# A change to a kernel

A Trainium2 kernel in Tile. Each change is traced through the code before it is run; then its result is given, and at the end why.

## The inputs

The reference program's inputs, by name, type and shape:

~~~text
x: float32 [4, 64, 256, 256]
L0_conv_c1_w: float32 [64, 64, 3, 3]
L0_conv_c1_b: float32 [64]
L0_conv_c2_w: float32 [128, 64]
L0_conv_c2_b: float32 [128]
L0_conv_sh_w: float32 [64, 1, 1, 3]
L0_conv_sh_b: float32 [64]
L0_conv_sv_w: float32 [64, 1, 3, 1]
L0_conv_sv_b: float32 [64]
L0_conv_gate_w: float32 [3, 64]
L0_conv_e0_w1: float32 [2, 64]
L0_conv_e0_b1: float32 [2]
L0_conv_e0_w2: float32 [2, 64]
L0_conv_e0_b2: float32 [2]
L0_conv_e0_w3: float32 [64, 2]
L0_conv_e0_b3: float32 [64]
L0_conv_e1_w1: float32 [4, 64]
L0_conv_e1_b1: float32 [4]
L0_conv_e1_w2: float32 [4, 64]
L0_conv_e1_b2: float32 [4]
L0_conv_e1_w3: float32 [64, 4]
L0_conv_e1_b3: float32 [64]
L0_conv_e2_w1: float32 [8, 64]
L0_conv_e2_b1: float32 [8]
L0_conv_e2_w2: float32 [8, 64]
L0_conv_e2_b2: float32 [8]
L0_conv_e2_w3: float32 [64, 8]
L0_conv_e2_b3: float32 [64]
L0_conv_proj_w: float32 [64, 64]
L0_conv_proj_b: float32 [64]
L1_conv_w1: float32 [64, 64, 3, 3]
L1_conv_b1: float32 [64]
L1_conv_gamma1: float32 [64]
L1_conv_beta1: float32 [64]
L1_conv_w2: float32 [64, 64, 3, 3]
L1_conv_b2: float32 [64]
L1_conv_gamma2: float32 [64]
L1_conv_beta2: float32 [64]
~~~

## The kernel

This version passes the check below. Lines that stand in the diff are not repeated here, as marked.

~~~python
# ... lines 1 to 5 stand in the diff
from concourse._compat import with_exitstack
F32 = mybir.dt.float32
F32R = mybir.dt.float32r
AF = mybir.ActivationFunctionType
ALU = mybir.AluOpType
AX = mybir.AxisListType
PSUM = bass.MemoryType.PSUM
DRAM = bass.MemoryType.DRAM
B, C, H, W = 4, 64, 256, 256
P = 128
NPAIR = H // 2
NSKEW = NPAIR + 1
PW = W + 2
# ... lines 19 to 24 stand in the diff
LOWS = (2, 4, 8)
NLOW = sum(LOWS)
GN_EPS = 1e-5
BN_EPS = 1e-5
KEEP = 14
QMAX = 127.0
ROUND = 12582912.0
# ... lines 32 to 38 stand in the diff
    stat = ctx.enter_context(tc.tile_pool(name="stat", bufs=2))
    ring = ctx.enter_context(tc.tile_pool(name="ring", bufs=3))
    psum = ctx.enter_context(tc.tile_pool(name="psum", bufs=1, space=PSUM))
    dram = ctx.enter_context(tc.tile_pool(name="dram", bufs=1, space=DRAM))
    BANKS = {"c": 2, "a": 2, "p": 1, "k": 1, "o": 2}
    def bank(tag, name):
# ... lines 45 to 56 stand in the diff
    def split_tiles(pool, name):
        tiles = [
            [pool.tile([P, CPAIR + 1, PW], F32R, name=f"half_{name}{i}{j}", bufs=1) for j in range(2)]
            for i in range(2)
        ]
        for t in (*tiles[0], *tiles[1]):
            nc.gpsimd.memset(t.bitcast(F32)[:, :, 0 : PW : PW - 1], 0.0)
        return tiles
    halves = split_tiles(layers.enter_context(tc.tile_pool(name="halves1", bufs=1)), "1")
    work = layers.enter_context(tc.tile_pool(name="work", bufs=2))
    def chunk_out(name, tag, bufs):
        return work.tile([P, CPAIR, W], F32, tag=tag, name=name, bufs=bufs)
    low = work.tile([P, NG // 4, GF], F32, name="low", bufs=1)
    plan = defaultdict(list)
    def at(step, order, call, *args):
        plan[step, order].append((call, args))
    eps = const.tile([P, 1], F32, name="eps")
    nc.vector.memset(eps, GN_EPS)
    eps_bn = const.tile([P, 1], F32, name="eps_bn")
    nc.vector.memset(eps_bn, BN_EPS)
    ones = const.tile([P, P], F32, name="ones")
    nc.vector.memset(ones, 1.0)
    zeros = const.tile([P, PW], F32, name="zeros")
    nc.vector.memset(zeros, 0.0)
    m128 = const.tile([P, io["m128"].shape[1]], F32, name="m128")
    def c128(name):
        return m128[:, col128[name][0] : col128[name][1]]
    def conv_weights(w):
# ... lines 85 to 95 stand in the diff
    wq = {n: const.tile([P, 6 * P], F32R, name=f"{n}_q") for n in ("w1", "w2")}
    w_scale = {n: column(f"scale_{n}") for n in ("w1", "w2")}
    sh = c128("sh")
    def weights():
        mset_t = chunk_out("mset", "o", 3)
        mset = flat(mset_t)[:, 0 : io["mset"].shape[1]]
        nc.sync.dma_start(mset, io["mset"])
        m64_t = chunk_out("m64", "o", 3)
        m64 = flat(m64_t)[0:C, 0 : io["m64"].shape[1]]
        nc.sync.dma_start(m64, io["m64"])
        def cset(name):
# ... lines 107 to 114 stand in the diff
        nc.vector.tensor_scalar(tap_bias, sv_sum, sh_bias, c128("sv_b"), ALU.mult, ALU.add)
        for i in range(2):
            nc.vector.tensor_scalar(end[:, i : i + 1], sh[:, 2 * i : 2 * i + 1], c128("c2_ba"), None, ALU.mult)
        nc.vector.tensor_scalar(ends, end, sv_sum, None, ALU.mult)
        nc.vector.tensor_scalar(outer, zeros[:, 0:W], sh_bias, None, ALU.add)
        nc.vector.tensor_tensor(outer[:, 0 : W : W - 1], outer[:, 0 : W : W - 1], end, ALU.subtract)
        nc.vector.tensor_scalar(outer, outer, c128("sv_outer"), None, ALU.mult)
# ... lines 122 to 129 stand in the diff
        ps = bank("o", "ps_pw3")
        nc.tensor.matmul(ps[:, 0, 0:C], c64("w3"), c64("proj_t")[:, 0:C], start=True, stop=True)
        nc.vector.tensor_copy(pw3, ps[:, 0, 0:C])
        ps = bank("o", "ps_pb3")
        nc.tensor.matmul(ps[:, 0, 0:3], c64("proj_t"), c64("b3"), start=True, stop=True)
        nc.vector.tensor_copy(pb3, ps[:, 0, 0:3])
        for name in ("w1", "w2"):
            w = cset(name)
            top = stat.tile([P, 1], F32, tag="s1", name=f"top_{name}")
            nc.vector.tensor_reduce(top, w, AX.X, ALU.max, apply_absolute_value=True)
            top_all = stat.tile([P, 1], F32, tag="s2", name=f"top_all_{name}")
            nc.gpsimd.partition_all_reduce(top_all, top, P, bass_isa.ReduceOp.max)
            scale = w_scale[name]
            nc.vector.tensor_scalar(scale, top_all, 1.0 / QMAX, None, ALU.mult)
            inv = stat.tile([P, 1], F32, tag="s3", name=f"inv_{name}")
            nc.vector.reciprocal(inv, scale)
            nc.vector.tensor_scalar(w, w, inv, ROUND, ALU.mult, ALU.add)
            nc.vector.tensor_scalar(w, w, ROUND, None, ALU.subtract)
            nc.vector.tensor_scalar(wq[name], w, QMAX, -QMAX, ALU.min, ALU.max)
    def combine(mv, n, avg, eps_t, out, name):
        mean = out[:, 0:1]
        ps = bank("k", f"ps_m_{name}")
        nc.tensor.matmul(ps[:, 0, 0:n], avg, mv[:, :, 0], start=True, stop=True)
        nc.vector.tensor_reduce(mean, ps[:, 0, 0:n], AX.X, ALU.add)
        nc.vector.tensor_scalar(mean, mean, 1.0 / n, None, ALU.mult)
        d = stat.tile([P, n], F32, tag="cd", name=f"d_{name}")
        nc.vector.tensor_scalar(d, mv[:, :, 0], mean, None, ALU.subtract)
        nc.vector.tensor_tensor(d, d, d, ALU.mult)
        nc.vector.tensor_tensor(d, d, mv[:, :, 1], ALU.add)
        ps = bank("p", f"ps_v_{name}")
        nc.tensor.matmul(ps[:, 0, 0:n], avg, d, start=True, stop=True)
        var = stat.tile([P, 1], F32, tag="cv", name=f"var_{name}")
        nc.vector.tensor_reduce(var, ps[:, 0, 0:n], AX.X, ALU.add)
        nc.scalar.activation(var, var, AF.Sqrt, bias=eps_t, scale=1.0 / n)
        nc.vector.reciprocal(out[:, 1:2], var)
    def group_norm(st, avg, out, name):
        mv = stat.tile([P, 1, 2], F32, tag="mv", name=f"mv_{name}")
        nc.vector.bn_aggr(mv[:, 0, :], flat(st))
        combine(mv, 1, avg, eps, out, name)
    def convolve(ps, w, tiles, i, n, matrices=(0, 1)):
        w = conv_weights(w)
        terms = [(kx, m, t) for m in matrices for kx in range(3) for t in tiles]
        for j, (kx, m, t) in enumerate(terms):
            nc.tensor.matmul(
                ps[:, 0:n, :],
                w[:, kx, m, :],
                t[:, i + m : i + m + n, kx : kx + W],
                start=(j == 0),
                stop=(j == len(terms) - 1),
            )
    def prepare(halves, y, k, a=0, e=CPAIR + 1):
        upper, lower = (t[:, a:e, 1 : 1 + W] for t in halves[k % 2])
        nc.scalar.activation(upper, y[:, a:e, :], AF.Copy)
        nc.vector.tensor_tensor(lower, y[:, a:e, :], upper.bitcast(F32), ALU.subtract)
    gn1, gn2, c1s, c1_bias = {}, {}, {}, {}
    bn1 = const.tile([P, B, 2], F32, name="bn1")
    bn2 = const.tile([P, B, 2], F32, name="bn2")
    st_x, x_in = {}, {}
    def stats_load(b, k, tag, bufs):
        x_in[b, k] = chunk_out(f"xs_in_{b}_{k}", tag, bufs)
        nc.sync.dma_start(flat(x_in[b, k]), x_s[b][:, k * CPAIR * W : (k + 1) * CPAIR * W])
    def stats_group(b, g):
        if g == 0:
            st_x[b] = stat.tile([P, NG, 6], F32, tag="st_x", name=f"st_x{b}")
        t = x_in[b, g // CG]
        i = g % CG * GP
        nc.vector.bn_stats(st_x[b][:, g, :], t[:, i : i + GP, :])
    def stats_end(b):
        own = stat.tile([P, 2], F32, tag="gx", name=f"gx_{b}")
        group_norm(st_x.pop(b), c128("avgx"), own, f"x{b}")
        gn1[b] = stat.tile([P, 2], F32, tag="gn1", name=f"gn1_{b}")
# ... lines 201 to 300 stand in the diff
            nc.tensor.matmul(
                flat(ps)[32 * q : 32 * q + 32], c128("e_w1"), xss.pop((b, 4 * j + q)), start=True, stop=True
            )
        nc.vector.scalar_tensor_tensor(low[:, j, :], flat(ps), c128("e_b1"), k_sb.pop((b, j)), ALU.add, ALU.mult)
    wm, out_bias, ys, st_y = {}, {}, {}, {}
    def gate(b):
        psum_t = stat.tile([P, 1], F32, tag="s1", name=f"psum_{b}")
        nc.vector.tensor_reduce(psum_t, pooled.pop(b), AX.X, ALU.add)
        spread = stat.tile([P, P], F32, tag="spread", name=f"spread_{b}", bufs=1)
        nc.vector.tensor_scalar(spread, ones, psum_t, 1.0 / (H * W), ALU.mult, ALU.mult)
        ps = bank("o", f"ps_g_{b}")
        nc.tensor.matmul(ps[:, 0, 0:3], spread, c128("gate"), start=True, stop=True)
        lg = stat.tile([P, 3], F32, tag="lg", name=f"lg_{b}")
        nc.vector.tensor_copy(lg, ps[:, 0, 0:3])
        mx = stat.tile([P, 1], F32, tag="s2", name=f"mx_{b}")
        nc.vector.tensor_reduce(mx, lg, AX.X, ALU.max)
        nc.vector.tensor_scalar(lg, lg, mx, None, ALU.subtract)
        g = stat.tile([P, 3], F32, tag="gate", name=f"gate_{b}")
        nc.scalar.activation(g, lg, AF.Exp)
        tot = stat.tile([P, 1], F32, tag="s3", name=f"tot_{b}")
        nc.vector.tensor_reduce(tot, g, AX.X, ALU.add)
        nc.vector.reciprocal(tot, tot)
        nc.vector.tensor_scalar(g, g, tot, None, ALU.mult)
        keep = stat.tile([P, 3], F32, tag="keep", name=f"keep_{b}")
        beat = stat.tile([P, 2], F32, tag="beat", name=f"beat_{b}")
        for e in range(3):
            for n, o in enumerate(j for j in range(3) if j != e):
                nc.vector.tensor_tensor(
                    beat[:, n : n + 1], g[:, o : o + 1], g[:, e : e + 1], ALU.is_ge if o < e else ALU.is_gt
                )
            nc.vector.tensor_tensor(keep[:, e : e + 1], beat[:, 0:1], beat[:, 1:2], ALU.mult)
        nc.vector.tensor_scalar(keep, keep, -1.0, 1.0, ALU.mult, ALU.add)
        nc.vector.tensor_tensor(g, g, keep, ALU.mult)
        wm[b] = stat.tile([P, 2, C], F32, tag="wm", name=f"wm_{b}")
        for par in range(2):
            pick = stat.tile([P, 3], F32, tag="pick", name=f"pick_{b}_{par}")
            nc.vector.tensor_tensor(pick, g, c128(f"of_{par}"), ALU.mult)
            row = stat.tile([P, 1], F32, tag="row", name=f"row_{b}_{par}")
            nc.vector.tensor_reduce(row, pick, AX.X, ALU.add)
            nc.vector.tensor_scalar(wm[b][:, par, :], pw3, row, None, ALU.mult)
        pick = stat.tile([P, 3], F32, tag="pick", name=f"pick_{b}_b")
        nc.vector.tensor_tensor(pick, g, pb3, ALU.mult)
        out_bias[b] = stat.tile([P, 1], F32, tag="ob", name=f"ob_{b}")
        nc.vector.tensor_reduce(out_bias[b], pick, AX.X, ALU.add)
        nc.vector.tensor_tensor(out_bias[b], out_bias[b], c128("proj_b"), ALU.add)
    def out_load(b, k):
        ys[b, k] = chunk_out(f"y_{b}_{k}", "o", 3)
        nc.sync.dma_start(ys[b, k], t1_d[b][:, k * CPAIR : (k + 1) * CPAIR, :])
    def out_groups(b, j):
        if j == 0:
            st_y[b] = stat.tile([P, NG, 6], F32, tag="st_y", name=f"st_y{b}", bufs=1)
        pss = []
        for g in (2 * j, 2 * j + 1):
            q = slice(32 * (g % 4), 32 * (g % 4) + 32)
            ps = bank("o", f"ps_o_{b}_{g}")
# ... lines 356 to 367 stand in the diff
        nc.vector.tensor_scalar(gn2[b][:, 2:3], gn2[b][:, 0:1], gn2[b][:, 1:2], -1.0, ALU.mult, ALU.mult)
    y_in, h_out, st_h = {}, {}, {}
    def conv1_load(b, k):
        y = y_in[b, k] = dense_in(f"yn_{b}_{k}", CPAIR + 1)
        a = 1 if k == 0 else 0
        nc.sync.dma_start(y[:, a : CPAIR + 1, :], y_d[b][:, k * CPAIR + a - 1 : (k + 1) * CPAIR, :])
    def conv1_prepare(b, k):
        y = y_in.pop((b, k))
        a = 1 if k == 0 else 0
        if k == 0:
            nc.gpsimd.memset(y[:, 0, :], 0.0)
        nc.scalar.activation(y[:, a:, :], y[:, a:, :], AF.Identity, bias=gn2[b][:, 2:3], scale=gn2[b][:, 1:2])
        prepare(halves, y, k)
    def conv1(b, s):
        if s == 0:
            st_h[b] = stat.tile([P, NG + 1, 6], F32, tag="st_h", name=f"st_h{b}")
        k, i = s // CG, s % CG * GP
        st = st_h[b]
        ps = bank("ca"[s % 2], f"ps_h_{b}_{s}")
        if s < NG:
            if i == 0:
                h_out[b] = chunk_out(f"h1_{b}_{k}", "s", 2)
            h = h_out[b][:, i : i + GP, :]
            convolve(ps, wq["w1"], halves[k % 2], i, GP)
            nc.scalar.activation(h, ps, AF.Identity, bias=c128("b1"), scale=w_scale["w1"])
            if s == 0:
                nc.vector.bn_stats(st[0:C, NG, :], h[0:C, 0, :])
                nc.vector.bn_stats(st[:, 0, :], h[:, 1, :])
            else:
                nc.vector.bn_stats(st[:, s, :], h)
            if s % CG == CG - 1:
                nc.scalar.dma_start(h1_d[b][:, k * CPAIR : (k + 1) * CPAIR, :], h_out.pop(b))
        else:
            h = stat.tile([P, 1, W], F32, tag="h_end", name=f"h_end_{b}")
            convolve(ps, wq["w1"], halves[(NCH - 1) % 2], CPAIR, 1, (0,))
            nc.scalar.activation(h, ps[:, 0:1, :], AF.Identity, bias=c128("b1"), scale=w_scale["w1"])
            nc.vector.bn_stats(st[C:P, NG, :], h[C:P, 0, :])
            nc.scalar.dma_start(h1_d[b][:, NPAIR:NSKEW, :], h)
            nc.vector.bn_aggr(bn1[:, b, :], flat(st_h.pop(b)))
    for k in range(NCH):
        stats_load(0, k, *(("s", 2), ("o", 3))[k % 2])
        if k == 0:
            nc.sync.dma_start(m128, io["m128"])
        for g in range(k * CG, (k + 1) * CG):
            stats_group(0, g)
    for k in range(2):
        front_load(0, k)
    weights()
# ... lines 416 to 461 stand in the diff
            call(*args)
    def bn_affine(mv, gamma, beta, out, name):
        ms = stat.tile([P, 2], F32, tag="ms", name=f"ms_{name}")
        combine(mv, B, c128("avg2"), eps_bn, ms, name)
        nc.vector.tensor_tensor(out[:, 0:1], ms[:, 1:2], c128(gamma), ALU.mult)
        t = stat.tile([P, 1], F32, tag="s1", name=f"t_{name}")
        nc.vector.tensor_tensor(t, ms[:, 0:1], out[:, 0:1], ALU.mult)
        nc.vector.tensor_tensor(out[:, 1:2], c128(beta), t, ALU.subtract)
    h_in = {}
    chunks = [(b, k) for b in range(B) for k in range(NCH)]
    def conv2_load(i):
        b, k = chunks[i]
        h = h_in[i] = dense_in(f"h_{b}_{k}", CPAIR + 1)
        nc.sync.dma_start(h, h1_d[b][:, k * CPAIR : (k + 1) * CPAIR + 1, :])
    def conv2_prepare(i):
        b, k = chunks[i]
        h = h_in.pop(i)
        cuts = (0, GP + 1, CPAIR + 1) if i == 0 else (0, CPAIR + 1)
        for a, e in zip(cuts, cuts[1:]):
            nc.scalar.activation(h[:, a:e, :], h[:, a:e, :], AF.Relu, bias=ss1[:, 1:2], scale=ss1[:, 0:1])
            if k == 0 and a == 0:
                nc.gpsimd.memset(h[C:P, 0, :], 0.0)
            if k == NCH - 1:
                nc.gpsimd.memset(h[0:C, CPAIR, :], 0.0)
            prepare(halves2, h, k, a, e)
    for i in range(2):
        conv2_load(i)
    ss1 = const.tile([P, 2], F32, name="ss1")
    bn_affine(bn1, "g1", "be1", ss1, "bn1")
    layers.close()
    kept = ctx.enter_context(tc.tile_pool(name="kept", bufs=1, reuse_waits="tile"))
    halves_pool = ExitStack()
    halves2 = split_tiles(
        halves_pool.enter_context(tc.tile_pool(name="halves2", bufs=1, reuse_waits="tile")), "2"
    )
    conv2_prepare(0)
    h2 = {}
    def chunk_h2(b, k):
        h2[b, k] = kept.tile([P, CPAIR, W], F32, tag="h2", name=f"h2_{b}_{k}", bufs=KEEP)
        return h2[b, k]
    for i, (b, k) in enumerate(chunks):
        if k == 0:
            st = stat.tile([P, NG, 6], F32, tag="st_h", name=f"st_h2_{b}")
        h = chunk_h2(b, k)
        for n in range(CG):
            if n == 0 and i + 2 < len(chunks):
                conv2_load(i + 2)
            if n == 0 and i + 1 < len(chunks):
                conv2_prepare(i + 1)
            ps = bank("ca"[n % 2], f"ps_h2_{b}_{k}_{n}")
            convolve(ps, wq["w2"], halves2[k % 2], n * GP, GP)
            o = h[:, n * GP : (n + 1) * GP, :]
            nc.scalar.activation(o, ps, AF.Identity, bias=c128("b2"), scale=w_scale["w2"])
            nc.vector.bn_stats(st[:, k * CG + n, :], o)
        if i < len(chunks) - KEEP:
            nc.scalar.dma_start(h2_d[b][:, k * CPAIR : (k + 1) * CPAIR, :], h)
            del h2[b, k]
        if k == NCH - 1:
            nc.vector.bn_aggr(bn2[:, b, :], flat(st))
    steps = chunks[-KEEP:] + chunks[:-KEEP]
    shift = const.tile([P, B], F32, name="shift")
    ss2 = const.tile([P, 2], F32, name="ss2")
    y_of = {}
    halves_pool.close()
    end = ctx.enter_context(tc.tile_pool(name="end", bufs=2, reuse_waits="tile"))
    AHEAD = 4
    def end_load(i):
        b, k = steps[i]
        if i % 5 < 3:
            y_of[i] = dense_in(f"y_end_{b}_{k}", CPAIR)
        else:
            y_of[i] = end.tile([P, CPAIR, W], F32, tag="y", name=f"y_end_{b}_{k}")
        nc.sync.dma_start(y_of[i], y_d[b][:, k * CPAIR : (k + 1) * CPAIR, :])
    for i in range(AHEAD):
        end_load(i)
    bn_affine(bn2, "g2", "be2", ss2, "bn2")
    for b in range(B):
        nc.vector.tensor_scalar(shift[:, b : b + 1], gn2[b][:, 2:3], ss2[:, 1:2], None, ALU.add)
    for i, (b, k) in enumerate(steps):
        if i + AHEAD < len(steps):
            end_load(i + AHEAD)
        y, h = y_of.pop(i), h2.pop((b, k))
        v = end.tile([P, CPAIR, W], F32, tag="v", name=f"v_{b}_{k}")
        nc.scalar.activation(v, y, AF.Identity, bias=shift[:, b : b + 1], scale=gn2[b][:, 1:2])
        nc.vector.scalar_tensor_tensor(h, h, ss2[:, 0:1], v, ALU.mult, ALU.add)
        nc.vector.scalar_tensor_tensor(h, h, 0.0, y, ALU.max, ALU.add)
        for par in range(2):
            nc.sync.dma_start(out_v[b, par][:, k * CPAIR : (k + 1) * CPAIR, :], h[par * C : (par + 1) * C])
        j = i - 3 + KEEP
        if i >= 3 and j < len(steps):
            b2, k2 = steps[j]
            nc.sync.dma_start(chunk_h2(b2, k2), h2_d[b2][:, k2 * CPAIR : (k2 + 1) * CPAIR, :])
def _packed(parts, rows):
    import numpy as np
    at, cols, n = {}, [], 0
    for name, a in parts.items():
        a = np.asarray(a).reshape(rows, -1)
        at[name] = (n, n + a.shape[1])
        cols.append(a)
        n += a.shape[1]
    return np.ascontiguousarray(np.concatenate(cols, axis=1)), at
def _layout(a):
    import numpy as np
    f = np.float32
    def pair(t, taps):
        z = np.zeros_like(t[..., 0, :])
        return np.concatenate(
            [np.stack([z if k is None else t[..., k, :] for k in outs], -2) for outs in taps]
        )
    N = None
    TO_SKEWED = (((N, 0), (0, 1)), ((1, 2), (2, N)))
    TO_ALIGNED = (((1, 0), (0, N)), ((N, 2), (2, 1)))
    def conv(w, how):
        t = w.transpose(1, 3, 2, 0)
        return np.stack([pair(t, taps) for taps in how], 2)
    def twice(v):
        return np.concatenate([v, v])
    def diagonal(m):
        z = np.zeros_like(m)
        return np.concatenate([np.concatenate([m, z], 1), np.concatenate([z, m], 1)])
    def rank_rows(v):
        v = np.concatenate([v, np.zeros((16 - NLOW, v.shape[1]), f)])
        return np.tile(v, (8, 1))
    e = [{k: np.asarray(a[f"L0_conv_e{i}_{k}"]) for k in ("w1", "b1", "w2", "b2", "w3", "b3")} for i in range(3)]
    l0 = {k[8:]: np.asarray(v) for k, v in a.items() if k.startswith("L0_conv_")}
    l1 = {k[8:]: np.asarray(v) for k, v in a.items() if k.startswith("L1_conv_")}
    w1, w2 = (np.concatenate([x[k] for x in e]) for k in ("w1", "w2"))
    w3 = np.concatenate([x["w3"] for x in e], axis=1)
    low_b1, low_b2 = (np.concatenate([x[k] for x in e])[:, None] for k in ("b1", "b2"))
    sv = l0["sv_w"].reshape(C, 3)
    c2_a = l0["c2_w"][:C].T
    expert = np.repeat(np.arange(3), LOWS)
    of = np.zeros((2, 4, 2, 16, 3), f)
    for par in range(2):
# ... lines 596 to 602 stand in the diff
        "avg2": (chan[:, None] == chan[None]).astype(f) / 2,
        "avgx": (np.arange(P)[:, None] // 4 == np.arange(P)[None] // 4).astype(f) / 4,
        "from_x": (np.arange(P)[:, None] == 2 * chan[None]).astype(f),
        "gate": twice(l0["gate_w"].T),
        "of_0": of[0], "of_1": of[1],
        "sh": twice(l0["sh_w"].reshape(C, 3)),
        "sv": twice(sv), "sv_outer": np.concatenate([sv[:, 0], sv[:, 2]]),
        "e_b1": rank_rows(low_b1), "e_b2": rank_rows(low_b2),
        "c1_b": twice(l0["c1_b"]), "c2_ba": twice(l0["c2_b"][:C]), "sh_b": twice(l0["sh_b"]),
        "sv_b": twice(l0["sv_b"]), "proj_b": twice(l0["proj_b"]),
        "b1": twice(l1["b1"]), "g1": twice(l1["gamma1"]), "be1": twice(l1["beta1"]),
        "b2": twice(l1["b2"]), "g2": twice(l1["gamma2"]), "be2": twice(l1["beta2"]),
# ... lines 615 to 622 stand in the diff
        "c2_bk": l0["c2_b"][C:],
        "w2_t": rank_rows(w2).T,
        "w3": rank_rows(w3.T).T,
        "proj_t": np.tile(l0["proj_w"].T, (1, 2)),
        "b3": np.stack([x["b3"] for x in e], 1),
    }
    return _packed(m128, P), _packed(mset, P), _packed(m64, C)
def kernel(**inputs):
    import numpy as _np
    import concourse.bacc as _bacc
    from concourse.bass_utils import run_bass_kernel_spmd as _run
    (m128, col128), (mset, colset), (m64, col64) = _layout(inputs)
    arrays = {"x": _np.ascontiguousarray(inputs["x"]), "m128": m128, "mset": mset, "m64": m64}
    nc = _bacc.Bacc("TRN2", target_bir_lowering=False, num_devices=1, dynamic_dma_scratch_size=1024)
    io = {n: nc.dram_tensor(f"in_{n}", a.shape, F32, kind="ExternalInput").ap() for n, a in arrays.items()}
    io["out"] = nc.dram_tensor("out_0", (B, C, H, W), F32, kind="ExternalOutput").ap()
    with tile.TileContext(nc) as tc:
        conv_preact_kernel(tc, io, col128, colset, col64)
    r = _run(nc, [{f"in_{n}": a for n, a in arrays.items()}], core_ids=[0])
    return r.results[0]["out_0"]
~~~

## The check

Each version is built for the chip and then run in the instruction-level simulator with its race detector on. The run must end, and the outputs must be finite and agree with the reference within bounds. A version can fail by a data race, a semaphore race, a deadlock, NaN or inf, wrong values, a read of memory that it has not written, or a refusal by the build. The simulator fills memory that was never written with NaN and refuses most reads of bytes that still belong to an earlier tile. Tile gives a tile its slot at its first write; tiles of one tag take their slots in the order in which the code first writes them, while other ready work may be reordered; a deadlock over slots is found when the kernel is built. The race detector takes semaphore waits and drains, with what follows from them, as order. Queue order serves between TensorE's matmuls and transposes, except in the row-tile case below; on another engine it does not order a compute instruction's write after an earlier compute instruction's read, whatever the distance. It also counts as data races, when nothing orders them, two engines on one PSUM bank and 32-partition quadrant, reads included; two matmuls from different row tiles of one tiling mode into one bank and quadrant; and two Pool instructions in which different Q7 cores both read or both write the same 16 partitions, the cores being counted from each operand's start partition. A wait on an engine's compute instruction covers its earlier compute instructions. Most reads of SBUF or PSUM bytes last written under another tensor's name are refused, padding included.

## Change 1, to the kernel above

~~~diff
--- before.py
+++ after.py
@@ -1,5 +1,6 @@
 from collections import defaultdict
 from contextlib import ExitStack
+from itertools import zip_longest
 import concourse.bass as bass
 import concourse.tile as tile
 from concourse import bass_isa, mybir
@@ -19,6 +20,7 @@
 GP = 2
 GF = GP * W
 NG = NPAIR // GP
+NOCT = NG // 2
 CG = 4
 CPAIR = CG * GP
 NCH = NG // CG
@@ -32,7 +34,6 @@
 @with_exitstack
 def conv_preact_kernel(ctx: ExitStack, tc: tile.TileContext, io, col128, colset, col64):
     nc = tc.nc
-    x_v = io["x"].rearrange("b c (r two) w -> b two c r w", two=2)
     x_s = io["x"].rearrange("b c (two r) w -> b (c two) (r w)", two=2)
     out_v = io["out"].rearrange("b c (r two) w -> b two c r w", two=2)
     const = ctx.enter_context(tc.tile_pool(name="const", bufs=1))
@@ -45,12 +46,13 @@
         return psum.tile([P, GP, W], F32, tag=tag, name=name, bufs=BANKS[tag])
     t1_d = [dram.tile([P, NPAIR, W], F32, name=f"t1_d{b}") for b in range(B)]
     y_d = [dram.tile([P, NPAIR, W], F32, name=f"y_d{b}") for b in range(B)]
+    y_v = [t.rearrange("(slot c) (q half) w -> half slot c q w", slot=2, half=2) for t in y_d]
     h1_d = [dram.tile([P, NSKEW, W], F32, name=f"h1_d{b}") for b in range(B)]
     h2_d = [dram.tile([P, NPAIR, W], F32, name=f"h2_d{b}") for b in range(B)]
     def flat(t):
         return t.rearrange("p a b -> p (a b)")
     def chunk_in(name):
-        return ring.tile([P, CPAIR + 1, PW], F32, tag="in", name=name)
+        return ring.tile([P, CPAIR + 2, PW], F32, tag="in", name=name)
     def dense_in(name, n):
         return flat(chunk_in(name))[:, 0 : n * W].rearrange("p (a b) -> p a b", b=W)
     layers = ExitStack()
@@ -85,11 +87,12 @@
         return w.rearrange("p (k m o) -> p k m o", k=3, m=2)
     def column(name, n=1):
         return const.tile([P, n], F32, name=name)
-    av = const.tile([P, 2, P], F32, name="av")
+    av = const.tile([P, 3, C], F32, name="av")
     sv_sum, sh_sum, sh_bias, tap_bias = (column(n) for n in ("sv_sum", "sh_sum", "sh_bias", "tap_bias"))
     end, ends = column("end", 2), column("ends", 2)
     outer = const.tile([P, W], F32, name="outer")
-    wk = const.tile([P, 2, 32], F32, name="wk")
+    wk = const.tile([P, 2, 2, 32], F32, name="wk")
+    both = const.tile([P, P], F32, name="both")
     k_bias = column("k_bias")
     pw3 = const.tile([P, C], F32, name="pw3")
     pb3 = column("pb3", 3)
@@ -107,8 +110,7 @@
             return mset[:, colset[name][0] : colset[name][1]]
         def c64(name):
             return m64[:, col64[name][0] : col64[name][1]]
-        for m in range(2):
-            nc.vector.tensor_tensor(av[:, m, :], cset(f"c2_a{m}"), cset(f"sv_{m}"), ALU.mult)
+        nc.vector.tensor_tensor(flat(av), cset("c2_a"), cset("sv"), ALU.mult)
         nc.vector.tensor_reduce(sv_sum, c128("sv"), AX.X, ALU.add)
         nc.vector.tensor_reduce(sh_sum, sh, AX.X, ALU.add)
         nc.vector.tensor_scalar(sh_bias, sh_sum, c128("c2_ba"), c128("sh_b"), ALU.mult, ALU.add)
@@ -122,8 +124,11 @@
         nc.vector.memset(wk, 0.0)
         ps = bank("k", "ps_wk")
         nc.tensor.matmul(ps[:, 0, 0:NLOW], c64("c2_k"), c64("w2_t")[:, 0:NLOW], start=True, stop=True)
-        nc.vector.tensor_copy(wk[0:C, 0, 0:NLOW], ps[0:C, 0, 0:NLOW])
-        nc.vector.tensor_copy(wk[C:P, 1, 16 : 16 + NLOW], ps[C:P, 0, 0:NLOW])
+        for s in range(2):
+            half = slice(s * C, s * C + C)
+            for i in range(2):
+                nc.vector.tensor_copy(wk[half, s, i, 16 * i : 16 * i + NLOW], ps[half, 0, 0:NLOW])
+        nc.vector.memset(both, 0.0)
         ps = bank("p", "ps_kb")
         nc.tensor.matmul(ps[:, 0, 0:1], c64("w2_t"), c64("c2_bk"), start=True, stop=True)
         nc.vector.tensor_tensor(k_bias, ps[:, 0, 0:1], c128("e_b2"), ALU.add)
@@ -201,100 +206,183 @@
         ps = bank("k", f"ps_gx_{b}")
         nc.tensor.matmul(ps[:, 0, 0:2], c128("from_x"), own, start=True, stop=True)
         nc.vector.tensor_copy(gn1[b], ps[:, 0, 0:2])
-        c1s[b] = stat.tile([P, 6 * P], F32, tag="c1s", name=f"c1s_{b}")
-        nc.vector.tensor_scalar(c1s[b], c128("c1"), gn1[b][:, 1:2], None, ALU.mult)
+        c1s[b] = stat.tile([P, 3, 3, C], F32, tag="c1s", name=f"c1s_{b}")
+        nc.vector.tensor_scalar(
+            c1s[b].rearrange("p a b c -> p (a b c)"), c128("c1"), gn1[b][:, 1:2], None, ALU.mult
+        )
+        for half in (slice(0, C), slice(C, P)):
+            nc.vector.tensor_reduce(both[half, half], c1s[b][half].rearrange("p a b c -> p c (a b)"), AX.X, ALU.add)
         ps = bank("p", f"ps_cb_{b}")
-        for i in range(6):
-            nc.tensor.matmul(
-                ps[:, 0, 0:1], c1s[b][:, i * P : (i + 1) * P], gn1[b][:, 0:1], start=(i == 0), stop=(i == 5)
-            )
+        nc.tensor.matmul(ps[:, 0, 0:1], both, gn1[b][:, 0:1], start=True, stop=True)
         c1_bias[b] = stat.tile([P, 1], F32, tag="c1b", name=f"c1b_{b}")
         nc.vector.tensor_tensor(c1_bias[b], c128("c1_b"), ps[:, 0, 0:1], ALU.subtract)
-    xs_of, hs, xss, k_sb, pooled = {}, {}, {}, {}, {}
+    xs_of, hs, xss, k_sb, pooled, open_c, open_a = {}, {}, {}, {}, {}, {}, {}
+    queued = mybir.DependencyInfo(mybir.DependencyClass.NoSync, mybir.DependencyReason.DATA)
+    finished = mybir.DependencyInfo(mybir.DependencyClass.Sync, mybir.DependencyReason.DATA)
+    tick = column("tick")
+    phase, between, done = [], [], []
+    def depend(ins, others, how):
+        for i in others:
+            tc.add_manual_dep(ins.ins, i.ins.name, how, reason="bank change")
+    def divide(ins):
+        if phase:
+            last = phase.pop()
+            depend(last, phase, queued)
+            phase.clear()
+            depend(ins, [last], queued)
+            done[:] = [nc.gpsimd.memset(tick, 0.0)]
+            depend(done[0], [last], finished)
+        between[:] = [ins]
+    def quarter(ps, out_half, in_half, w, rhs, at_out, **flags):
+        o, i = (slice(h * C, h * C + C) for h in (out_half, in_half))
+        ins = nc.tensor.matmul(ps[o, at_out[0] : at_out[1], :], w[i], rhs[i], **flags)
+        if phase:
+            depend(ins, phase[:1], queued)
+        else:
+            depend(ins, between, queued)
+            depend(ins, done, finished)
+        phase.append(ins)
+    def rounds(*lists):
+        for calls in zip_longest(*lists):
+            for call in calls:
+                if call:
+                    quarter(*call[0], **call[1])
     def front_load(b, k):
         x = xs_of[b, k] = chunk_in(f"x_{b}_{k}")
-        a = 1 if k == 0 else 0
-        for par in range(2):
+        for half, slot, first in ((0, 1, 0), (0, 2, 1), (1, 0, -1), (1, 1, 2)):
+            row, last = 2 * k * CPAIR + first, min(2 * (k + 1) * CPAIR, H - 1)
+            if row < 0:
+                row, slot = row + 4, slot + 2
+            n = (last - row) // 4 + 1
+            if slot == 0 or (half, slot) == (0, 1) or n > CG:
+                n = min(n, CG + 1)
+            else:
+                n = min(n, CG)
             nc.sync.dma_start(
-                x[par * C : (par + 1) * C, a : CPAIR + 1, 1 : 1 + W],
-                x_v[b, par][:, k * CPAIR + a - 1 : (k + 1) * CPAIR, :],
+                x[half * C : half * C + C, slot : slot + 2 * n - 1 : 2, 1 : 1 + W],
+                io["x"][b][:, row : row + 4 * n - 3 : 4, :],
             )
     def front_pad(b, k):
         x, mean = xs_of[b, k], gn1[b][:, 0:1]
-        edges = zeros[:, 0 : 2 * CPAIR + 2].rearrange("p (a b) -> p a b", b=2)
+        edges = zeros[:, 0 : 2 * CPAIR + 4].rearrange("p (a b) -> p a b", b=2)
         nc.gpsimd.tensor_scalar(x[:, :, 0 : PW : PW - 1], edges, mean, None, ALU.add)
         if k == 0:
-            nc.gpsimd.tensor_scalar(x[:, 0, :], zeros, mean, None, ALU.add)
+            nc.gpsimd.tensor_scalar(x[C:P, 0, :], zeros[C:P], mean[C:P], None, ALU.add)
         if k == NCH - 1:
-            last = xs_of[b, "end"] = stat.tile([P, 1, PW], F32, tag="x_end", name=f"x_end_{b}")
-            nc.gpsimd.tensor_scalar(last[:, 0, :], zeros, mean, None, ALU.add)
-    def front_conv(b, s):
-        if s == 0:
+            nc.gpsimd.tensor_scalar(x[0:C, CPAIR + 1, :], zeros[0:C], mean[0:C], None, ALU.add)
+    def conv_tile(b, n, t, in_half, first, last):
+        ps, x = open_c[n, t], xs_of[b, n // 2]
+        base = 4 * (n % 2) + 1
+        if in_half == t:
+            terms = ([(1, base), (2, base + 1)], [(0, base), (1, base + 1)])
+        elif t == 0:
+            terms = ([(0, base - 1)], [(2, base)])
+        else:
+            terms = ([(0, base + 1)], [(2, base + 2)])
+        lists = []
+        for out_half in range(2):
+            calls = [(ky, kx, slot) for ky, slot in terms[out_half] for kx in range(3)]
+            lists.append(
+                [
+                    (
+                        (ps, out_half, in_half, c1s[b][:, ky, kx, :], x[:, slot : slot + 3 : 2, kx : kx + W], (0, GP)),
+                        dict(start=(first and i == 0), stop=(last and i == len(calls) - 1)),
+                    )
+                    for i, (ky, kx, slot) in enumerate(calls)
+                ]
+            )
+        return lists
+    def front_conv_a(b, n):
+        if n == 0:
             pooled[b] = stat.tile([P, NG], F32, tag="pooled", name=f"pooled_{b}")
-        ps = bank("c", f"ps_c_{b}_{s}")
-        if s < NG:
-            n = GP
-            convolve(ps, c1s[b], (xs_of[b, s // CG],), s % CG * GP, n)
-        else:
-            n = 1
-            w = conv_weights(c1s[b])
-            last = (xs_of[b, NCH - 1][:, CPAIR : CPAIR + 1, :], xs_of.pop((b, "end")))
-            for i, (kx, m) in enumerate((kx, m) for kx in range(3) for m in range(2)):
-                nc.tensor.matmul(ps[:, 0:1, :], w[:, kx, m, :], last[m][:, :, kx : kx + W], start=(i == 0), stop=(i == 5))
-        h = hs[b, s] = work.tile([P, GP, W], F32, tag="h", name=f"h_{b}_{s}", bufs=6)
-        nc.scalar.activation(flat(h[:, 0:n, :]), flat(ps[:, 0:n, :]), AF.Gelu, bias=c1_bias[b])
-        if s == 0:
-            nc.gpsimd.memset(h[C:P, 0, :], 0.0)
-        if s == NG:
-            nc.gpsimd.memset(h[0:C, 0, :], 0.0)
-    def front_taps(b, g):
-        ps = bank("a", f"ps_a_{b}_{g}")
-        h, after = hs[b, g], hs[b, g + 1]
-        nc.tensor.matmul(flat(ps), av[:, 0, :], flat(h), start=True, stop=False)
-        nc.tensor.matmul(ps[:, 0, :], av[:, 1, :], h[:, 1, :], start=False, stop=False)
-        nc.tensor.matmul(ps[:, 1, :], av[:, 1, :], after[:, 0, :], start=False, stop=True)
-        t = work.tile([P, GP, W], F32, tag="t", name=f"t_{b}_{g}")
-        nc.scalar.activation(flat(t), flat(ps), AF.Identity, bias=tap_bias, scale=sh[:, 1:2])
-        nc.vector.scalar_tensor_tensor(
-            t[:, :, 1:W], ps[:, :, 0 : W - 1], sh[:, 0:1], t[:, :, 1:W], ALU.mult, ALU.add
-        )
-        nc.vector.scalar_tensor_tensor(
-            t[:, :, 0 : W - 1], ps[:, :, 1:W], sh[:, 2:3], t[:, :, 0 : W - 1], ALU.mult, ALU.add
-        )
-        nc.vector.tensor_tensor(
-            t[:, :, 0 : W : W - 1],
-            t[:, :, 0 : W : W - 1],
-            ends.unsqueeze(1).to_broadcast([P, GP, 2]),
-            ALU.subtract,
-        )
-        if g == 0:
-            nc.vector.tensor_tensor(t[0:C, 0, :], t[0:C, 0, :], outer[0:C], ALU.subtract)
-        if g == NG - 1:
-            nc.vector.tensor_tensor(t[C:P, 1, :], t[C:P, 1, :], outer[C:P], ALU.subtract)
-        xss[b, g] = work.tile([P, GF], F32, tag="xs", name=f"xs_{b}_{g}", bufs=5)
-        nc.scalar.activation(xss[b, g], flat(t), AF.Gelu, accum_out=pooled[b][:, g : g + 1])
+        for t in range(2):
+            open_c[n, t] = bank("c", f"ps_c_{b}_{n}_{t}")
+        rounds(*conv_tile(b, n, 0, 0, True, False), *conv_tile(b, n, 1, 1, True, False))
+    def front_conv_b(b, n):
+        rounds(*conv_tile(b, n, 1, 0, False, True), *conv_tile(b, n, 0, 1, False, True))
+        for t in range(2):
+            h = hs[b, n, t] = work.tile([P, GP, W], F32, tag=f"h{t}", name=f"h_{b}_{n}_{t}", bufs=5)
+            nc.scalar.activation(flat(h), flat(open_c.pop((n, t))), AF.Gelu, bias=c1_bias[b])
+    def taps_lists(b, n, slot, in_half, first, last):
+        ps = open_a[n, slot]
+        own = [(hs[b, n, t], (0, GP), 0) for t in range(2)]
+        above = [(hs[b, n - 1, 1], (0, 1), 1)] if n > 0 else []
+        above += [(hs[b, n, 1], (1, 2), 0)]
+        below = [(hs[b, n, 0], (0, 1), 1)]
+        below += [(hs[b, n + 1, 0], (1, 2), 0)] if n < NOCT - 1 else []
+        terms = {
+            (0, 0): ([(1, [own[0]])], [(1, [own[1]])]),
+            (0, 1): ([(2, [own[0]]), (0, above)], [(0, [own[0]]), (2, [own[1]])]),
+            (1, 0): ([(0, [own[0]]), (2, [own[1]])], [(0, [own[1]]), (2, below)]),
+            (1, 1): ([(1, [own[0]])], [(1, [own[1]])]),
+        }[slot, in_half]
+        lists = []
+        for out_half in range(2):
+            calls = [(tap, *piece) for tap, pieces in terms[out_half] for piece in pieces]
+            lists.append(
+                [
+                    (
+                        (ps, out_half, in_half, av[:, tap, :], h[:, q : q + to[1] - to[0], :], to),
+                        dict(start=(first and i == 0), stop=(last and i == len(calls) - 1)),
+                    )
+                    for i, (tap, h, to, q) in enumerate(calls)
+                ]
+            )
+        return lists
+    def front_taps_a(b, n):
+        for slot in range(2):
+            open_a[n, slot] = bank("a", f"ps_a_{b}_{n}_{slot}")
+        rounds(*taps_lists(b, n, 1, 0, True, False), *taps_lists(b, n, 0, 1, True, False))
+    def front_taps_b(b, n):
+        rounds(*taps_lists(b, n, 0, 0, False, True), *taps_lists(b, n, 1, 1, False, True))
+        for slot in range(2):
+            ps = open_a.pop((n, slot))
+            t = work.tile([P, GP, W], F32, tag="t", name=f"t_{b}_{n}_{slot}")
+            nc.scalar.activation(flat(t), flat(ps), AF.Identity, bias=tap_bias, scale=sh[:, 1:2])
+            nc.vector.scalar_tensor_tensor(
+                t[:, :, 1:W], ps[:, :, 0 : W - 1], sh[:, 0:1], t[:, :, 1:W], ALU.mult, ALU.add
+            )
+            nc.vector.scalar_tensor_tensor(
+                t[:, :, 0 : W - 1], ps[:, :, 1:W], sh[:, 2:3], t[:, :, 0 : W - 1], ALU.mult, ALU.add
+            )
+            nc.vector.tensor_tensor(
+                t[:, :, 0 : W : W - 1],
+                t[:, :, 0 : W : W - 1],
+                ends.unsqueeze(1).to_broadcast([P, GP, 2]),
+                ALU.subtract,
+            )
+            if n == 0 and slot == 0:
+                nc.vector.tensor_tensor(t[0:C, 0, :], t[0:C, 0, :], outer[0:C], ALU.subtract)
+            if n == NOCT - 1 and slot == 1:
+                nc.vector.tensor_tensor(t[C:P, 1, :], t[C:P, 1, :], outer[C:P], ALU.subtract)
+            g = 2 * n + slot
+            xss[b, g] = work.tile([P, GF], F32, tag="xs", name=f"xs_{b}_{g}", bufs=6)
+            nc.scalar.activation(xss[b, g], flat(t), AF.Gelu, accum_out=pooled[b][:, g : g + 1])
     def front_k(b, j):
         ps = bank("k", f"ps_k_{b}_{j}")
-        for i, (m, o) in enumerate(((0, 0), (1, 0), (1, 1))):
+        for t in range(2):
             for q in range(4):
-                out = ps[32 * q : 32 * q + 32]
-                if i == 0:
-                    out, rhs = flat(out), flat(hs[b, 4 * j + q])
-                else:
-                    out, rhs = out[:, o, :], hs[b, 4 * j + q + o][:, 1 - o, :]
-                nc.tensor.matmul(out, wk[:, m, :], rhs, start=(i == 0), stop=(i == 2))
-        for q in range(4):
-            hs.pop((b, 4 * j + q))
+                nc.tensor.matmul(
+                    flat(ps)[32 * q : 32 * q + 32],
+                    wk[:, q % 2, t, :],
+                    flat(hs[b, 2 * j + q // 2, t]),
+                    start=(t == 0),
+                    stop=(t == 1),
+                )
         k_sb[b, j] = work.tile([P, GF], F32, tag="k", name=f"k_{b}_{j}")
         nc.scalar.activation(k_sb[b, j], flat(ps), AF.Identity, bias=k_bias)
-    def front_proj(b, g):
+    def front_proj(b, n, slot):
+        g = 2 * n + slot
         ps = bank("p", f"ps_p_{b}_{g}")
-        nc.tensor.matmul(flat(ps), c128("proj"), xss[b, g], start=True, stop=True)
-        k, i = g // CG, g % CG * GP + 1
-        t1 = xs_of[b, k][:, i : i + GP, 1 : 1 + W]
+        divide(nc.tensor.matmul(flat(ps), c128("proj"), xss[b, g], start=True, stop=True))
+        k, i = n // 2, 4 * (n % 2) + 1 + slot
+        t1 = xs_of[b, k][:, i : i + 3 : 2, 1 : 1 + W]
         nc.vector.tensor_tensor(t1, ps, t1, ALU.add)
         if g % CG == CG - 1:
             nc.sync.dma_start(t1_d[b][:, k * CPAIR : (k + 1) * CPAIR, :], xs_of[b, k][:, 1 : CPAIR + 1, 1 : 1 + W])
+    def front_divide(b, n):
+        ps = bank("p", f"ps_n_{b}_{n}")
+        divide(nc.tensor.matmul(ps[:, 0, 0:1], ones, ones[:, 0:1], start=True, stop=True))
     def front_q(b, j):
         ps = bank("k", f"ps_q_{b}_{j}")
         for q in range(4):
@@ -356,12 +444,18 @@
             nc.tensor.matmul(flat(ps), flat(wm[b])[q], low[q, g // 4, :], start=True, stop=True)
             pss.append(ps)
         for g, ps in zip((2 * j, 2 * j + 1), pss):
-            k, i = g // CG, g % CG * GP
-            y = ys[b, k][:, i : i + GP, :]
+            k, i = g // CG, g % CG // 2 * 4 + g % 2
+            y = ys[b, k][:, i : i + 3 : 2, :]
             nc.vector.scalar_tensor_tensor(y, ps, out_bias[b], y, ALU.add, ALU.add)
             nc.vector.bn_stats(st_y[b][:, g, :], y)
             if g % CG == CG - 1:
-                nc.sync.dma_start(y_d[b][:, k * CPAIR : (k + 1) * CPAIR, :], ys.pop((b, k)))
+                y = ys.pop((b, k))
+                for half in range(2):
+                    for slot in range(2):
+                        nc.sync.dma_start(
+                            y_v[b][half, slot][:, k * CG : (k + 1) * CG],
+                            y[half * C : half * C + C, slot : CPAIR - 1 + slot : 2],
+                        )
     def out_end(b):
         gn2[b] = const.tile([P, 3], F32, name=f"gn2_{b}")
         group_norm(st_y.pop(b), c128("avg4"), gn2[b][:, 0:2], f"y{b}")
@@ -416,46 +510,53 @@
     stats_end(0)
     for k in range(2):
         front_pad(0, k)
-    F_STEPS = NG + 1
+    F_STEPS = NOCT
+    CONV1 = B * F_STEPS
     def plan_front(b):
         t = b * F_STEPS
         for k in range(NCH):
             if b > 0 or k >= 2:
-                at(t + 4 * k - 5, 0, front_load, b, k)
-                at(t + 4 * k - 4, 1, front_pad, b, k)
-        for s in range(NG + 1):
-            at(t + s, 2, front_conv, b, s)
-        for g in range(NG):
-            at(t + g + 2, 4, front_taps, b, g)
-            at(t + g + 3, 6, front_proj, b, g)
+                at(t + 2 * k - 1, 0, front_load, b, k)
+                at(t + 2 * k - 1, 1, front_pad, b, k)
+        for n in range(NOCT):
+            at(t + n, 2, front_conv_a, b, n)
+            at(t + n, 5, front_conv_b, b, n)
+            at(t + n + 2, 6, front_taps_a, b, n)
+            at(t + n + 2, 9, front_taps_b, b, n)
+            at(t + n + 3, 3, front_proj, b, n, 0)
+            at(t + n + 3, 7, front_proj, b, n, 1)
         for j in range(NG // 4):
-            at(t + 4 * j + 5, 5, front_k, b, j)
-            at(t + 4 * j + 6, 7, front_q, b, j)
-        at(t + NG + 3, 5, gate, b)
+            at(t + 2 * j + 3, 4, front_k, b, j)
+            at(t + 2 * j + 4, 8, front_q, b, j)
+        if b == 0:
+            for n in range(3):
+                at(n, 3, front_divide, b, n)
+                at(n, 7, front_divide, b, n)
+        at(t + NOCT + 2, 1, gate, b)
     def plan_stats(b, t, per):
         for k in range(NCH):
             at(t + int((k - 1) * CG / per), 0, stats_load, b, k, "s", 2)
         for g in range(NG):
-            at(t + int(g / per), 9, stats_group, b, g)
-        at(t + int(NG / per) + 1, 9, stats_end, b)
-    def plan_out(b, t, per):
+            at(t + int(g / per), 10, stats_group, b, g)
+        at(t + int(NG / per) + 1, 10, stats_end, b)
+    def plan_out(b, t, per, order):
         for k in range(NCH):
             at(t + int((k - 1.5) * 2 / per) - 1, 0, out_load, b, k)
         for j in range(NG // 2):
-            at(t + int(j / per), 3, out_groups, b, j)
-        at(t + int(NG / 2 / per) + 1, 9, out_end, b)
+            at(t + int(j / per), order, out_groups, b, j)
+        at(t + int(NG / 2 / per) + 1, 10, out_end, b)
     def plan_conv1(b):
-        t = B * F_STEPS + b * (NG + 1)
+        t = CONV1 + b * (NG + 1)
         for k in range(NCH):
-            at(t + 4 * k - (6 if k < 3 else 9), 0, conv1_load, b, k)
-            at(t + 4 * k - 4, 1, conv1_prepare, b, k)
+            at(CONV1 - 1 + 2 * k if b == 0 and k < 3 else t + 4 * k - 9, 0, conv1_load, b, k)
+            at(t + (-1, 2)[k] if b == 0 and k < 2 else t + 4 * k - 4, 1, conv1_prepare, b, k)
         for s in range(NG + 1):
             at(t + s, 2, conv1, b, s)
     for b in range(B):
         plan_front(b)
         if b < B - 1:
-            plan_stats(b + 1, b * F_STEPS + 2, 1.15)
-        plan_out(b, (b + 1) * F_STEPS + 5, 0.64 if b < B - 1 else 0.25)
+            plan_stats(b + 1, b * F_STEPS + 2, 2.35)
+        plan_out(b, (b + 1) * F_STEPS + 3, 1.25 if b < B - 1 else 0.25, 4)
         plan_conv1(b)
     for key in sorted(plan):
         for call, args in plan[key]:
@@ -596,7 +697,7 @@
         of[par, :, par, np.arange(NLOW), expert] = 1.0
     chan = np.arange(P) % C
     m128 = {
-        "c1": conv(l0["c1_w"], TO_SKEWED),
+        "c1": twice(l0["c1_w"].transpose(1, 2, 3, 0)),
         "e_w1": diagonal(np.concatenate([w1.T, np.zeros((C, 16 - NLOW), f)], 1)),
         "proj": diagonal(l0["proj_w"].T),
         "avg4": (chan[:, None] // 2 == chan[None] // 2).astype(f) / 4,
@@ -615,8 +716,7 @@
     }
     mset = {
         "w1": conv(l1["w1"], TO_SKEWED), "w2": conv(l1["w2"], TO_ALIGNED),
-        **{f"c2_a{m}": pair(np.stack([c2_a] * 3, 1), taps) for m, taps in enumerate(TO_ALIGNED)},
-        **{f"sv_{m}": pair(np.stack([sv.T] * C), taps) for m, taps in enumerate(TO_ALIGNED)},
+        "c2_a": twice(np.stack([c2_a] * 3, 1)), "sv": twice(np.stack([sv.T] * C)),
     }
     m64 = {
         "c2_k": np.tile(l0["c2_w"][C:], (1, 2)),
~~~

### Trace

1. The diff, hunk by hunk.
- Import, `NOCT = 32` (NG = 64, NCH = 16, CPAIR = 8); `x_v` removed.
- `y_v`, a view of `y_d`; ring tag "in" grows to 10 rows (bufs 3).
- `av` [P,3,C], `wk` [P,2,2,32], new `both`; the `av` product, `wk` copies and `memset(both)`.
- `stats_end`: `c1s` [P,3,3,C], reduces into `both`, one bias matmul.
- `divide`/`quarter`: 64×64 matmuls on banks "c" and "a" with manual edges and a Pool `tick`.
- New `front_load`/`front_pad` row layout, conv and taps in halves a/b, tags h0/h1 (5) and xs (6), `front_k`, `front_proj`, `front_divide`.
- `out_groups`: strided y and four stores.
- Plan and host layouts.

2. Loads, k=0. Half 0: first=0 gives n=5, rows 0,4,..,16 in slots 1,3,..,9; first=1 gives rows 1,5,9,13 in slots 2..8. Half 1: first=-1 becomes row 3, slot 2, n=4, rows 3..15 in slots 2..8; first=2 gives rows 2..14 in slots 1..7. `front_pad` fills `x[C:P,0,:]`.
- k=1, half 1: rows 15..31 in slots 0..8, n=5.
- k=15: last=255, so half 0 first=0 gives n=4, and slot 9 is filled by `x[0:C, CPAIR+1]`.
- Are half 0 slot 0 or half 1 slot 9 interiors read? With base 1 or 5, `base-1` occurs only for t=0, in_half=1. `base+2` (slots 7,9) occurs only for t=1, in_half=0. The `t1_d` store reads slots 1..8. All are written.

3. Conv arithmetic, n=0. Tile t=0, out half 0 takes ky1 from slots 1,3 (rows 0,4), ky2 from rows 1,5 and ky0 from half 1 slots 0,2 (rows -1,3): outputs rows 0,4. Out half 1 gives rows 1,5, with ky2 from rows 2,6. Tile t=1 gives rows 2,6 and 3,7, the last taking rows 4,8 from half 0. So `hs[n,t][half o, q]` is row 8n+4q+2t+o.

4. Taps. Slot 0, out half 0 is row 4q: centre own[0] half 0, tap 2 own[0] half 1, tap 0 `above` (row 8n-1, then row 3). Slot 0 half 1 is row 4q+2; slot 1 holds 4q+1 and 4q+3, with `below`. This equals the x layout of slots `1+slot, 3+slot` read by `front_proj`. The first call of each `first` list covers (0, GP) with start=True on its own two quadrants; partial pieces accumulate later. Skipped pieces at n=0 and n=31 act as zero padding, and `outer` is applied to rows 0 and 255.

5. `front_k`: quarter q is group 4j+q = oct 2j+q//2, slot q%2. `wk[half s, s, t, 16t..]` picks half s of `hs[.,t]`, row 4q'+2t+s, into sub-half t. That matches xss half t of slot s. In `out_groups`, i = 0,1,4,5 with step 2 matches t1 indices. The store maps `y[half, slot+2q]` to `y_d` partition slot·64+c, pair 2(4k+q)+half, row 16k+4q+2·half+slot. Correct. `both` is zeroed in `weights()` before `stats_end(0)`, and its diagonal blocks sum the nine taps.

6. Do two row tiles meet in one bank and quadrant unordered? The Trainium skill, PSUM — Partial Sum Buffer, leaves this ordering to software. Conv a writes bank t from row tile t; conv b writes it from the other row tile.
- Per step the phase writers are conv_a (2), conv_b (5), taps_a (6), taps_b (9), with `divide` at 3 and 7.
- `divide` queues `last` behind the phase, and `tick` has a Sync edge on `last`. The next phase's first matmul has a Sync edge on `tick`, and the rest are queued behind `phase[:1]`. A wait on `last` covers earlier PE work.
- Steps 0..2 use `front_divide`; from step 3 `front_proj` covers every step to 130, beyond the last taps at 96+33=129.
- taps_b and the next conv_a share a phase but use different banks, as do conv_b and taps_a. Reused slots are ordered through their ACT/DVE readers.
- Steps 128,129 have no front conv; taps_a and taps_b are still split at 7.
This closes.

7. In-place hazard on x. `front_proj` overwrites x slots; was every conv read issued before? proj(n) comes at n+3, after conv_b(n+1) at n+1, whose `base-1` read for odd n is slot 4. Each chunk holds its own copies of neighbouring rows. Closed by plan order.

8. Ring "in", 3 slots. Chunk k is written at step 2k-1 and released after proj(2k+1,1) at (2k+4,7) and its store. Chunk k+3 is written at 2k+5, so it fits; across batches b's k=0 falls at t-1, the same cadence. For b=3, chunks 13,14,15 free at 126,128,130. `conv1_load` k=0,1,2 come at 127,129,131: each follows its release. k=3 is at 128+12-9=131, listed after k=2, and waits for y0, freed by prepare(0) at 127. k=4 at 135 follows prepare(1) at 130. For b≥1, loads at t-9, t-5, t-1 take slots freed by prepares at t-13, t-9, t-5; the order-0 load waits for the order-1 prepare of the same step, whose inputs were loaded earlier on SP, so no cycle forms.

9. Tags h0/h1, 5 slots. `hs[n]` is written at (n,5). Last readers are taps(n+1) at n+3 and `front_k` at 2j+3, at most n+3. hs[n+5] comes at n+5. Tag xs, 6 slots: groups 4j..4j+3 are written at steps 2j+2, 2j+3 and read by `front_q` at (2j+4,8); group 4j+4 is written at (2j+4,9). At most four wait. Tag "a": conv1(0,1) at (129,2) precedes taps_a at 6, and taps close within their step. Tag "c" opens at 2 and closes at 5.

10. Stats, gate and `low`.
- `stats_end(b+1)` is at t+2+27+1 = t+30, before `front_pad(b+1,0)` at t+31.
- `gate` at (t+34,1) follows the last `pooled` write at (t+33,9).
- With T=(b+1)·32, out_groups jj runs at T+3+int(jj/1.25). `low[:,J]` is overwritten by `front_q(b+1,J)` at (T+2J+4,8). Its last reader jj=2J+1 runs at T+3 for J=0, T+5 for J=1 (write T+6) and T+27 for J=15 (write T+34).
- `low[:,15]` of b is written at (T+2,8), before any reader.
- `out_load` k=15 at T+3+21-1 follows the t1 store at T+2. For b=0,k=0: 35-3=32, store at 4.
- `out_end(0)` at 61 precedes conv1. For b=3, `out_end` is at 131+129=260, before conv1_prepare(3,0) at 323-4.

11. Space and operands. The ring grows 3×1032 B. h grows from 6 to 10 slots of 2 KiB (+8 KiB), xs +2 KiB. `m128` c1 shrinks 768 B, `c1s` 2×768 B, and `x_end` (2×1032 B) goes; `both` adds 512 B. Net growth is about 9 KiB; the total is not formed here. Quarter operands start at partition 0 or 64 on both inputs; the operands of each single Pool instruction in `front_pad` start at the same partition. Successive `tick` memsets are same-core writes to one tile.

12. Forecast. The index mapping, written bytes and slot counts all close. The riskiest new access is the row-tile change on banks "c" and "a", closed by `depend(ins, done, finished)`. SBUF growth in the layers phase remains the open risk. The version is expected to pass.

Verdict before the run: it passes the check (chance of passing: 66 in 100).

### Result

The version passed the check. It also gave the right result on a Trainium2 chip.

## Why change 1 passed

A near version failed with a data race:

~~~text
PsumBankConflict: PSUM bank conflict (core 0): PE WRITE(ps_c_0_0_1_322) and the earlier PE WRITE(ps_c_0_0_1_322) both use PSUM bank 5, partitions 0-31, and nothing orders them: the earlier instruction is PE instruction #31 and engine PE is only synchronized with PE instructions through #13. PSUM collision: two Tensor Engine matmuls from different row tiles (stationary operands at SBUF partitions 64 and 0, tiling mode 64x64) write the same PSUM bank quadrant (partitions 0-63 and 0-63) without ordering. The PE array runs different row tiles of one tiling mode concurrently; on trn2 this is NRT error 1004 (PSUM_COLLISION) at 4 or more fp32 columns per matmul and silently wrong sums at 1-2 column [cut]
~~~

From that version to this one:

~~~diff
--- before.py
+++ after.py
@@ -220,13 +220,17 @@
     queued = mybir.DependencyInfo(mybir.DependencyClass.NoSync, mybir.DependencyReason.DATA)
     finished = mybir.DependencyInfo(mybir.DependencyClass.Sync, mybir.DependencyReason.DATA)
-    before, phase, between = [], [], []
+    tick = column("tick")
+    phase, between, done = [], [], []
     def depend(ins, others, how):
         for i in others:
             tc.add_manual_dep(ins.ins, i.ins.name, how, reason="bank change")
     def divide(ins):
-        depend(ins, phase, queued)
         if phase:
-            before[:] = phase
+            last = phase.pop()
+            depend(last, phase, queued)
             phase.clear()
+            depend(ins, [last], queued)
+            done[:] = [nc.gpsimd.memset(tick, 0.0)]
+            depend(done[0], [last], finished)
         between[:] = [ins]
     def quarter(ps, out_half, in_half, w, rhs, at_out, **flags):
@@ -237,5 +241,5 @@
         else:
             depend(ins, between, queued)
-            depend(ins, before, finished)
+            depend(ins, done, finished)
         phase.append(ins)
     def rounds(*lists):
@@ -546,5 +550,5 @@
         for k in range(NCH):
             at(CONV1 - 1 + 2 * k if b == 0 and k < 3 else t + 4 * k - 9, 0, conv1_load, b, k)
-            at(CONV1 - 1 + 2 * k + k % 2 if b == 0 and k < 3 else t + 4 * k - 4, 1, conv1_prepare, b, k)
+            at(t + (-1, 2)[k] if b == 0 and k < 2 else t + 4 * k - 4, 1, conv1_prepare, b, k)
         for s in range(NG + 1):
             at(t + s, 2, conv1, b, s)
~~~

The weakest place is the change of row tile on banks "c" and "a". `front_conv_a` writes tile t=1 from `in_half` 1, and `front_conv_b` then accumulates into it from `in_half` 0. The Trainium skill, PSUM — Partial Sum Buffer, says that different row tiles may not use one bank at once and that software must order them. The check accepts queue order between matmuls except across row tiles of one tiling mode in one bank and quadrant.

The near version put `depend(ins, before, finished)` directly between matmuls. Its message names `ps_c_0_0_1_322`, stationary operands at partitions 64 and 0, and output partitions 0-63. The later matmul is likely the first of `conv_tile(b, n, 1, 0, False, True)`. PE was synchronized only through #13 and the earlier write was #31, so that edge gave no covering wait. The likely reason is that both ends are on PE; the builder is not printed.

This version routes the order through Pool. `last` is queued behind its phase, and `depend(done[0], [last], finished)` makes `nc.gpsimd.memset(tick, 0.0)` wait for `last`. `depend(ins, done, finished)` makes the next phase's first matmul wait for that memset. A wait on `last` covers earlier matmuls, and `phase[:1]` holds the rest behind the first. A `divide` at orders 3 and 7 separates each a half from its b half. The chip run gave the right result.

The trace in hindsight. Step 6 decided it, naming the chain through `tick`.

Step 7 slips: "for odd n is slot 4". `conv_b(n+1)` has base 5 for even n; for odd n it reads slots 0 and 2 of the next chunk.

Step 8 is false for b≥1: "freed by prepares at t-13, t-9, t-5". Chunks 13, 14, 15 of the previous batch are prepared at t-17, t-13, t-9, so a slot is already free and no load waits on a prepare of its own step.

Step 11 left the space total open; the build settles it. Step 6 took it that the manual edges become waits; the pass settles that for the route through Pool.

To carry over. When matmuls from different row tiles of one tiling mode write one PSUM bank and quadrant, check at every change of row tile there that a real semaphore wait or an explicit drain stands between them. Here a `Sync` edge from matmul to matmul left the pair unordered, and a chain through a Pool instruction ordered it.
